# A change to a kernel

A Trainium2 kernel in Tile for eight cores. Each change is traced through the code before it is run; then its result is given, and at the end why.

## The inputs

From the reference program:

~~~python
kernel_name = 'mk_conv_preact_d2_conv_nchw64_ce596e'
_drawn_inputs = setup_float32
def setup_float32(seed: int = 0):
    np.random.seed(seed)
    _w = jnp.asarray
    def _rec_inputs():
        import jax
        import jax.numpy as jnp
        _gk = jax.random.key(0)
        x = 1.508e-05 + 1 * jax.random.normal(jax.random.fold_in(_gk, 1), (16, 64, 256, 256), jnp.float32)
        return x
    x = _rec_inputs()
    def _L0_conv_setup():
        import jax, jax.numpy as jnp
        import numpy as np
        from jax import lax
        EPS = 1e-08
        def _depthwise_sobel(x):
            c = x.shape[1]
            kx = jnp.array([[-1.0, 0.0, 1.0], [-2.0, 0.0, 2.0], [-1.0, 0.0, 1.0]], dtype=x.dtype)
            ky = jnp.array([[1.0, 2.0, 1.0], [0.0, 0.0, 0.0], [-1.0, -2.0, -1.0]], dtype=x.dtype)
            wx = jnp.tile(kx[None, None], (c, 1, 1, 1))
            wy = jnp.tile(ky[None, None], (c, 1, 1, 1))
            dn = lax.conv_dimension_numbers(x.shape, wx.shape, ('NCHW', 'OIHW', 'NCHW'))
            gx = lax.conv_general_dilated(x, wx, window_strides=(1, 1), padding='SAME', dimension_numbers=dn, feature_group_count=c)
            gy = lax.conv_general_dilated(x, wy, window_strides=(1, 1), padding='SAME', dimension_numbers=dn, feature_group_count=c)
            return jnp.sqrt(gx * gx + gy * gy + EPS)
        key = jax.random.key(0)
        x = jax.random.normal(key, (16, 64, 256, 256), dtype=jnp.float32)
        return {'x': x}
    _L0_conv_all = _L0_conv_setup()
    _L0_conv_in = {k: v for k, v in _L0_conv_all.items() if k in ()}
    del _L0_conv_all
    def _L1_conv_setup():
        import jax, jax.numpy as jnp
        import numpy as np
        NC = 64
        B, H, W = (32, 128, 128)
        key = jax.random.key(0)
        kx, = jax.random.split(key, 1)
        x = jax.random.normal(kx, (B, NC, H, W), dtype=jnp.float32)
        exp_param = jnp.eye(NC, dtype=jnp.float32)[:, :, None, None]
        bias = jnp.zeros((NC, 1, 1), dtype=jnp.float32)
        return {'x': x, 'exp_param': exp_param, 'bias': bias}
    _L1_conv_all = _L1_conv_setup()
    _L1_conv_in = {k: v for k, v in _L1_conv_all.items() if k in ('exp_param', 'bias', )}
    del _L1_conv_all
    return {
        "x": x,
        "L1_conv_exp_param": _L1_conv_in["exp_param"],
        "L1_conv_bias": _L1_conv_in["bias"],
    }
def setup_float32(seed=0):
    import zlib
    import numpy as np
    out = dict(_drawn_inputs(seed))
    spreads = {'L1_conv_bias': (0.0, 0.419)}
    factors = {}
    for name, (base, spread) in spreads.items():
        noise = np.random.default_rng([zlib.crc32(name.encode()), seed]).standard_normal(out[name].shape)
        drawn = base * np.exp(spread * noise) if base else spread * noise
        out[name] = jnp.asarray(drawn.astype(out[name].dtype))
    for name, factor in factors.items():
        out[name] = (out[name] * factor).astype(out[name].dtype)
    return out
def setup_inputs():
    return {k: jnp.asarray(v).astype(jnp.bfloat16) for k, v in setup_float32(0).items()}
~~~

## The kernel

This version passes the check below.

~~~python
import contextlib
import math
import numpy as np
import concourse.bass as bass
import concourse.tile as tile
from concourse import mybir
from concourse.libnrt import get_dma_mask_from_physical, logical_to_physical_core_id
BF = mybir.dt.bfloat16
F32 = mybir.dt.float32
AF = mybir.ActivationFunctionType
ALU = mybir.AluOpType
NB = 16
C = 64
W = 256
RPC = 32
HR = 16
WP = W + 2
NPX = HR * W
CH = 2048
NCH = NPX // CH
ND = 3
NG = 4
NX = 4
DEPTH = 3
GROUPS = [list(range(8))]
def input_shard_spec():
    return {}
def _tables():
    ident = np.eye(128, dtype=np.float32)
    ch = np.arange(128) % C
    grp = (ch[:, None] // 2 == ch[None, :] // 2).astype(np.float32) / 32.0
    flags = np.ones((8, 128, 2), dtype=np.float32)
    flags[0, :64, 0] = 0.0
    flags[7, 64:, 1] = 0.0
    return ident, grp, flags
def _credit_signals():
    table = [()] * 128
    for base in range(0, 128, 8):
        zero = logical_to_physical_core_id(base, 0)
        to = []
        for q in range(1, 8):
            one = logical_to_physical_core_id(base + q, 0)
            mask = get_dma_mask_from_physical(zero, one)
            engines = [e for e in range(16) if mask >> e & 1]
            to.append((one, engines[q % len(engines)]))
        table[zero] = tuple(to)
    return tuple(table)
def kernel(tc: tile.TileContext, ins: dict, outs: list) -> None:
    nc = tc.nc
    x = ins["x"]
    out = outs[0]
    ident_np, grp_np, flags_np = _tables()
    signals = _credit_signals()
    ident_d = nc.inline_tensor(ident_np, name="ident_tab")
    grp_d = nc.inline_tensor(grp_np, name="grp_tab")
    flags_d = nc.inline_tensor(flags_np, name="flags_tab")
    pid = nc.sync.partition_id()
    row0 = nc.sync.snap(pid * RPC)
    rtop = nc.sync.snap((pid * RPC + 255) % 256)
    rbot = nc.sync.snap((pid * RPC + RPC) % 256)
    with contextlib.ExitStack() as es:
        cp = es.enter_context(tc.sbuf_pool(name="const", bufs=1))
        wp = es.enter_context(tc.sbuf_pool(name="wp", bufs=3))
        yp = es.enter_context(tc.sbuf_pool(name="yp", bufs=2))
        x1p = es.enter_context(tc.sbuf_pool(name="x1p", bufs=4))
        sp = es.enter_context(tc.sbuf_pool(name="small", bufs=3))
        lp = es.enter_context(tc.sbuf_pool(name="land", bufs=1))
        pp = es.enter_context(tc.psum_pool(name="pp", bufs=3))
        ps = es.enter_context(tc.psum_pool(name="ps", bufs=2))
        xbs = [lp.tile([128, HR + 2, WP], BF, name="xt%d" % k) for k in range(NX)]
        stage = lp.tile([128, HR + 2, WP], BF, name="stage")
        lands = [lp.tile([128, 7, CH], BF, name="land%d" % k) for k in range(ND)]
        gaths = [lp.tile([128, 8, 4], F32, name="gath%d" % k) for k in range(NG)]
        shared = [t[:] for t in (*lands, *gaths, *xbs)]
        nsems = NB + 2 + 2 * NB * NCH - ND + 2 * NX
        cc = es.enter_context(tc.collective(replica_groups=GROUPS, shared_outs=shared, sems=nsems))
        es.enter_context(tc.manual_schedule())
        xsems, xcreds = cc.sems[:NX], cc.sems[NX : 2 * NX]
        sems = iter(cc.sems[2 * NX :])
        xts = {}
        def load(i):
            xt = xbs[i % NX]
            nc.sync.dma_start(out=xt[0:64, 1:18, 1:257], in_=x[i, :, bass.ds(row0, 17), :])
            nc.sync.dma_start(out=xt[64:128, 0:17, 1:257], in_=x[i, :, bass.ds(row0 + 15, 17), :])
            nc.sync.dma_start(out=xt[0:64, 0:1, 1:257], in_=x[i, :, bass.ds(rtop, 1), :])
            nc.sync.dma_start(out=xt[64:128, 17:18, 1:257], in_=x[i, :, bass.ds(rbot, 1), :])
            xts[i] = xt
        def load_static(dst, i, r):
            lo, hi = RPC * r, RPC * r + RPC
            a = 1 if r == 0 else 0
            nc.sync.dma_start(out=dst[0:64, a:18, 1:257], in_=x[i, :, lo - 1 + a : lo + 17, :])
            b = 17 if r == 7 else 18
            nc.sync.dma_start(out=dst[64:128, 0:b, 1:257], in_=x[i, :, lo + 15 : lo + 15 + b, :])
        def load_late(i):
            xt = xbs[i % NX]
            xsem, xcred = xsems[i % NX], xcreds[i % NX]
            for arm in tc.SwitchCoreId([mybir.EngineType.Pool, mybir.EngineType.SP], n=128):
                r = arm.logical % 8
                base = arm.logical - r
                one = logical_to_physical_core_id(base + 1, arm.node_id_4)
                zero = logical_to_physical_core_id(base, arm.node_id_4)
                if r == 0:
                    cc.remote_sem_update(
                        xcred, pid=one % 8, routing_id=arm.pa.rid,
                        dma_engine_mask=get_dma_mask_from_physical(arm.pa.phys, one), release=[xt[:]],
                    )
                    inc = bin(get_dma_mask_from_physical(one, zero)).count("1")
                    cc.wait_inc(xsem, inc, acquire=[xt[:]])
                    continue
                load_static(xt, i, r)
                if r == 1:
                    load_static(stage, i, 0)
                    inc = bin(get_dma_mask_from_physical(zero, one)).count("1")
                    cc.wait_inc(xcred, inc, block_collective=True)
                    cc.remote_dma(
                        xt[:], stage[:], remote_sem=xsem, pid=zero % 8, routing_id=arm.pa.rid,
                        dma_engine_mask=get_dma_mask_from_physical(arm.pa.phys, zero),
                    )
                else:
                    cc.wait_entry_barrier(synchronizes=[xt[:]])
            xts[i] = xt
        idf = cp.tile([128, 128], F32, name="idf")
        grp = cp.tile([128, 128], F32, name="grp")
        fl = cp.tile([128, 2], F32, name="fl")
        ebd = cp.tile([128, 128], BF, name="ebd")
        bias_b = cp.tile([128, 1], BF, name="bias_b")
        bias = cp.tile([128, 1], F32, name="bias")
        nfl = cp.tile([128, 2], F32, name="nfl")
        zer = cp.tile([128, HR + 2, 2], BF, name="zer")
        eps8 = cp.tile([128, 1], F32, name="eps8")
        eps5 = cp.tile([128, 1], F32, name="eps5")
        lnt = cp.tile([128, 1], F32, name="lnt")
        warm = cp.tile([128, 512], BF, name="warm")
        wt = {v: cp.tile([128, 128], BF, name="w%d" % int(v + 2)) for v in (1.0, 2.0, -1.0, -2.0)}
        dts = [cp.tile([128, HR, WP], BF, name="d%d" % k) for k in range(2)]
        nc.scalar.dma_start(out=idf[:], in_=ident_d[:, :])
        load(0)
        nc.scalar.dma_start(out=grp[:], in_=grp_d[:, :])
        nc.sync.dma_start(out=fl[:], in_=flags_d[bass.ds(pid, 1), :, :].rearrange("a p f -> (a p) f"))
        nc.vector.memset(ebd[:], 0.0)
        e2 = ins["L1_conv_exp_param"].rearrange("i j a b -> i (j a b)")
        bi = ins["L1_conv_bias"].rearrange("c a b -> c (a b)")
        for h in range(2):
            nc.scalar.dma_start(out=bias_b[h * 64 : h * 64 + 64, :], in_=bi)
            nc.scalar.dma_start(out=ebd[h * 64 : h * 64 + 64, h * 64 : h * 64 + 64], in_=e2)
        nc.vector.memset(zer[:], 0.0)
        nc.vector.memset(stage[:, 0, :], 0.0)
        nc.vector.memset(stage[:, :, 0:258:257], 0.0)
        nc.vector.memset(eps8[:], 1e-8)
        nc.vector.memset(eps5[:], 1e-5)
        nc.vector.memset(lnt[:], math.log(0.1))
        for k in range(2):
            nc.vector.memset(dts[k][:, :, 0:258:257], 0.0)
        for v in wt:
            nc.vector.tensor_scalar(out=wt[v][:], in0=idf[:], scalar1=v, scalar2=None, op0=ALU.mult)
        nc.vector.tensor_scalar(out=nfl[:], in0=fl[:], scalar1=-1.0, scalar2=1.0, op0=ALU.mult, op1=ALU.add)
        nc.vector.tensor_copy(out=bias[:], in_=bias_b[:])
        nex = [0]
        def exchange(st):
            gath = gaths[nex[0] % NG]
            nex[0] += 1
            sem = next(sems)
            inc = cc.remote_dma_broadcast_einops(gath[:], st[:], remote_sem=sem, repeat="R p f -> S p R f")
            cc.wait_inc(sem, inc, acquire=[gath[:]])
            return gath
        def totals(gath, k):
            tot = ps.tile([128, 8, 2], F32, name="sm", tag="sm")
            nc.tensor.matmul(tot[:], grp[:], gath[:, :, k : k + 2], start=True, stop=True)
            return tot
        def moments(tot, sc):
            nc.vector.tensor_reduce(
                out=sc[:, 0:2], in_=tot[:].rearrange("p r f -> p f r"), axis=mybir.AxisListType.X, op=ALU.add
            )
            nc.vector.scalar_tensor_tensor(
                out=sc[:, 2:3], in0=sc[:, 0:1], scalar=sc[:, 0:1], in1=sc[:, 1:2], op0=ALU.mult, op1=ALU.subtract
            )
        def pack(bn, st, k):
            nc.vector.bn_aggr(out=st[:, k : k + 2], in_=bn[:])
            nc.vector.scalar_tensor_tensor(
                out=st[:, k + 1 : k + 2], in0=st[:, k : k + 1], scalar=st[:, k : k + 1], in1=st[:, k + 1 : k + 2],
                op0=ALU.mult, op1=ALU.add,
            )
        ps_of, sqs, bn1s, bn2s, g1, g2, scs, x1s, sc2s, exs, lss, t1s, t2s = {}, {}, {}, {}, {}, {}, {}, {}, {}, {}, {}, {}, {}
        def stats1(i, k):
            if k == 0:
                bn1s[i] = sp.tile([128, 8, 6], F32, name="bn1")
            nc.vector.bn_stats(out=bn1s[i][:, k, :], in_=xts[i][:, 1 + 2 * k : 3 + 2 * k, 1:257])
        def d_main(i, eng, r0=1, r1=15):
            xt, d = xts[i], dts[i % 2]
            eng.tensor_tensor(out=d[:, r0:r1, 1:257], in0=xt[:, r0:r1, 1:257], in1=xt[:, r0 + 2 : r1 + 2, 1:257], op=ALU.subtract)
        def tot1(i):
            t1s[i] = totals(g1.pop(i), 2)
        def head1(i):
            xt, d = xts[i], dts[i % 2]
            sc = sp.tile([128, 8], F32, name="sc1")
            moments(t1s.pop(i), sc)
            nc.vector.tensor_scalar(out=sc[:, 5:7], in0=nfl[:], scalar1=sc[:, 0:1], scalar2=None, op0=ALU.mult)
            nc.vector.tensor_scalar(out=xt[:, :, 0:258:257], in0=zer[:], scalar1=sc[:, 0:1], scalar2=None, op0=ALU.add)
            nc.vector.tensor_scalar(out=xt[:, 0, 1:257], in0=xt[:, 0, 1:257], scalar1=fl[:, 0:1], scalar2=sc[:, 5:6], op0=ALU.mult, op1=ALU.add)
            nc.vector.tensor_scalar(out=xt[:, 17, 1:257], in0=xt[:, 17, 1:257], scalar1=fl[:, 1:2], scalar2=sc[:, 6:7], op0=ALU.mult, op1=ALU.add)
            nc.vector.tensor_tensor(out=d[:, 0:16:15, 1:257], in0=xt[:, 0:16:15, 1:257], in1=xt[:, 2:18:15, 1:257], op=ALU.subtract)
            nc.vector.tensor_scalar(out=sc[:, 3:4], in0=sc[:, 2:3], scalar1=-1.0, scalar2=1e-5, op0=ALU.mult, op1=ALU.add)
            nc.vector.reciprocal(out=sc[:, 4:5], in_=sc[:, 3:4])
            scs[i] = sc
        def conv(i, k):
            xt, d = xts[i], dts[i % 2]
            p = pp.tile([128, 1024], F32, name="p", tag="p")
            r = 2 * k
            gx, gy = p[:, 0:512], p[:, 512:1024]
            taps = [
                (gx, 1.0, xt[:, r : r + 2, 2:258], True, False),
                (gx, 1.0, xt[:, r + 2 : r + 4, 2:258], False, False),
                (gy, 1.0, d[:, r : r + 2, 0:256], True, False),
                (gy, 1.0, d[:, r : r + 2, 2:258], False, False),
                (gy, 2.0, d[:, r : r + 2, 1:257], False, True),
                (gx, 2.0, xt[:, r + 1 : r + 3, 2:258], False, False),
                (gx, -1.0, xt[:, r : r + 2, 0:256], False, False),
                (gx, -1.0, xt[:, r + 2 : r + 4, 0:256], False, False),
                (gx, -2.0, xt[:, r + 1 : r + 3, 0:256], False, True),
            ]
            for o, w, src, st, sp_ in taps:
                nc.tensor.matmul(o, wt[w][:], src, start=st, stop=sp_)
            ps_of[i, k] = p
        def square(i, k):
            sq = wp.tile([128, 1024], BF, name="sq")
            nc.scalar.activation(out=sq[:], in_=ps_of.pop((i, k))[:], func=AF.Square)
            sqs[i, k] = sq
        def add(i, k):
            sq = sqs.pop((i, k))
            if k == 0:
                x1s[i] = x1p.tile([128, NPX], BF, name="x1")
                bn2s[i] = sp.tile([128, 8, 6], F32, name="bn2")
            nc.vector.tensor_tensor(out=x1s[i][:, k * 512 : k * 512 + 512], in0=sq[:, 0:512], in1=sq[:, 512:1024], op=ALU.add)
        def mag_ln(i, q):
            ls = wp.tile([128, 1024], F32, name="ls", bufs=2)
            s = x1s[i][:, q * 1024 : q * 1024 + 1024]
            nc.scalar.activation(out=ls[:], in_=s, func=AF.Ln, scale=scs[i][:, 4:5], bias=eps8[:])
            lss[i, q] = ls
        def mag_exp(i, q):
            nc.scalar.activation(out=x1s[i][:, q * 1024 : q * 1024 + 1024], in_=lss.pop((i, q))[:], func=AF.Exp, scale=0.5)
        def x1_pair(i, q):
            s = x1s[i][:, q * 1024 : q * 1024 + 1024]
            s3 = s.rearrange("p (r w) -> p r w", w=W)
            nc.vector.tensor_tensor(out=s3, in0=s3, in1=xts[i][:, 1 + 4 * q : 5 + 4 * q, 1:257], op=ALU.add)
        def stats2(i, k):
            nc.vector.bn_stats(out=bn2s[i][:, k, :], in_=x1s[i][:, k * 512 : k * 512 + 512])
        def front_end(i):
            st = sp.tile([128, 4], F32, name="st")
            if not (0 <= i < NB - 2):
                nc.vector.memset(st[:], 0.0)
            if i >= 0:
                pack(bn2s.pop(i), st, 0)
            if i + 2 < NB:
                pack(bn1s.pop(i + 2), st, 2)
            g2[i] = g1[i + 2] = exchange(st)
        def tot2(i):
            t2s[i] = totals(g2.pop(i), 0)
        def back_moments(i):
            sc2s[i] = sp.tile([128, 8], F32, name="sc2")
            moments(t2s.pop(i), sc2s[i])
        def back_scales(i):
            sc = sc2s[i]
            nc.scalar.activation(out=sc[:, 4:5], in_=sc[:, 2:3], func=AF.Ln, scale=-1.0, bias=eps5[:])
            nc.scalar.activation(out=sc[:, 7:8], in_=sc[:, 4:5], func=AF.Exp, scale=0.5, bias=lnt[:])
            nc.scalar.activation(out=sc[:, 6:7], in_=sc[:, 4:5], func=AF.Exp, scale=-0.5)
        def back_shift(i):
            sc = sc2s[i]
            nc.vector.tensor_tensor(out=sc[:, 1:2], in0=sc[:, 7:8], in1=sc[:, 0:1], op=ALU.subtract)
        ys = {}
        def back_y(i, q):
            sc = sc2s[i]
            y = yp.tile([128, 1024], BF, name="y")
            x1c = x1s[i][:, q * 1024 : q * 1024 + 1024]
            nc.vector.tensor_scalar(out=y[:], in0=x1c, scalar1=sc[:, 1:2], scalar2=sc[:, 7:8], op0=ALU.add, op1=ALU.max)
            ys[i, q] = y
        def back_bias(i, q):
            x1c = x1s[i][:, q * 1024 : q * 1024 + 1024]
            nc.vector.tensor_scalar(out=x1c, in0=x1c, scalar1=bias[:], scalar2=None, op0=ALU.add)
        def back_ln(i, q):
            y = ys[i, q]
            nc.scalar.activation(out=y[:], in_=y[:], func=AF.Ln, scale=sc2s[i][:, 6:7])
        def back_mm(i, q):
            y = ys.pop((i, q))
            p = pp.tile([128, 1024], F32, name="p", tag="p")
            for a in (0, 512):
                nc.tensor.matmul(p[:, a : a + 512], ebd[:], y[:, a : a + 512], start=True, stop=True)
            ps_of[i, q, "b"] = p
        def back_exp(i, q):
            ex = wp.tile([128, 1024], BF, name="ex")
            nc.scalar.activation(out=ex[:], in_=ps_of.pop((i, q, "b"))[:], func=AF.Exp)
            exs[i, q] = ex
        def back_o(i, q):
            x1c = x1s[i][:, q * 1024 : q * 1024 + 1024]
            nc.vector.tensor_tensor(out=x1c, in0=exs.pop((i, q))[:], in1=x1c, op=ALU.add)
        out_v = out.rearrange("b c (R q r) w -> b q c R (r w)", R=8, q=4)
        nsend = [0]
        done = {}
        def send(i, c):
            o = x1s[i][:, c * CH : (c + 1) * CH]
            n = nsend[0]
            nsend[0] += 1
            land = lands[n % ND]
            sem = next(sems)
            credit = None
            if n >= ND:
                credit = next(sems)
                cc.remote_sem_update_broadcast(credit, signals=signals, release=[land[:]])
            for arm in tc.SwitchCoreId([mybir.EngineType.Pool, mybir.EngineType.SP], n=128):
                r = arm.logical % 8
                base = arm.logical - r
                if credit is not None:
                    cc.wait_inc(credit, 1, block_collective=True)
                if r:
                    tgt = logical_to_physical_core_id(base, arm.node_id_4)
                    cc.remote_dma(
                        land[:, r - 1, :], o, remote_sem=sem, pid=tgt % 8, routing_id=arm.pa.rid,
                        dma_engine_mask=get_dma_mask_from_physical(arm.pa.phys, tgt),
                    )
                    continue
                me = arm.pa.phys
                inc = 0
                for q in range(1, 8):
                    src = logical_to_physical_core_id(base + q, arm.node_id_4)
                    inc += bin(get_dma_mask_from_physical(src, me)).count("1")
                cc.wait_inc(sem, inc, acquire=[land[:]])
                stores = []
                for h in range(2):
                    stores.append(nc.sync.dma_start(out=out_v[i, h * 2 + c, :, 0, :], in_=o[h * 64 : h * 64 + 64, :]))
                for p0 in range(0, 128, 32):
                    h, c0 = p0 // 64, p0 % 64
                    stores.append(nc.sync.dma_start(out=out_v[i, h * 2 + c, c0 : c0 + 32, 1:8, :], in_=land[p0 : p0 + 32, :, :]))
                for one in stores:
                    mine = done.setdefault(base, [])
                    if len(mine) >= DEPTH:
                        tc.add_manual_dep(
                            one.ins, mine[-DEPTH].ins.name,
                            mybir.DependencyInfo(mybir.DependencyClass.Sync, mybir.DependencyReason.DATA),
                            reason="few stores queued",
                        )
                    mine.append(one)
        nc.scalar.preload_act_table_set("natural_log_exp_and_others")
        load(1)
        nc.vector.memset(warm[:], 0.0)
        for _ in range(6):
            p = pp.tile([128, 1024], F32, name="p", tag="p")
            for a in (0, 512):
                nc.tensor.matmul(p[:, a : a + 512], wt[1.0][:], warm[:], start=True, stop=True)
        d_main(0, nc.gpsimd, 1, 9)
        for k in range(8):
            stats1(0, k)
        front_end(-2)
        d_main(0, nc.vector, 9, 15)
        load(2)
        for k in range(3):
            stats1(1, k)
        tot1(0)
        head1(0)
        for k in range(3, 8):
            stats1(1, k)
        plan = []
        def at(key, fn, *args):
            plan.append((key, len(plan), fn, args))
        at(0.5, front_end, -1)
        for i in range(NB):
            t = 8 * i
            first = i == 0
            for k in range(8):
                at(t + k, conv, i, k)
                at(t + k + (0.9 if first else 1.0), square, i, k)
                at(t + k + (0.95 if first else 2.0), add, i, k)
                if i + 2 < NB:
                    at(t + k + (0.98 if first else 0.9), stats1, i + 2, k)
            for q in range(4):
                at(t + 2 * q + (1.96 if first else 3.1), mag_ln, i, q)
                at(t + 2 * q + (1.96 if first else 4.1), mag_exp, i, q)
                at(t + 2 * q + (1.97 if first else 5.1), x1_pair, i, q)
                at(t + 2 * q + (1.97 if first else 5.2), stats2, i, 2 * q)
                at(t + 2 * q + (1.97 if first else 5.3 if q == 3 else 6.1), stats2, i, 2 * q + 1)
            at(t + (8.2 if first else 11.7), front_end, i)
            if i + 1 < NB:
                at(t + 5.95, tot1, i + 1)
                at(t + 6.4, head1, i + 1)
                at(t + 1.0, d_main, i + 1, nc.gpsimd)
            if i + 3 < NB:
                at(t + 3.75, load if i + 3 < NX else load_late, i + 3)
            if first:
                start, step, lat = 11.4, 0.5, (0.0, 0.1, 0.1, 0.6, 0.8, 1.1)
                pre = (-0.4, -0.3, -0.2, -0.1)
            else:
                start, step, lat = t + 14 + 2 * (i > 3), 2, (-0.5, 0.15, 0.05, 0.95, 1.3, 2.05)
                pre = (-1.8, -1.5, -1.1, -0.7)
            for dt, fn in zip(pre, (tot2, back_moments, back_scales, back_shift)):
                at(start + dt, fn, i)
            for q in range(4):
                for dt, fn in zip(lat, (back_y, back_bias, back_ln, back_mm, back_exp, back_o)):
                    at(start + step * q + dt, fn, i, q)
            for c in range(NCH):
                at(start + step * (2 * c + 1) + lat[5] + 0.05, send, i, c)
        for _, _, fn, args in sorted(plan, key=lambda one: one[:2]):
            fn(*args)
~~~

## The check

Each version is built for the chip and then run in the instruction-level simulator with its race detector on. The run must end, and the outputs must be finite and agree with the reference within bounds. A version can fail by a data race, a semaphore race, a deadlock, NaN or inf, wrong values, a read of memory that it has not written, or a refusal by the build. The simulator fills memory that was never written with NaN and refuses most reads of bytes that still belong to an earlier tile. Tile gives a tile its slot at its first write; tiles of one tag take their slots in the order in which the code first writes them, while other ready work may be reordered; a deadlock over slots is found when the kernel is built.

## Change 1, to the kernel above

~~~diff
--- before.py
+++ after.py
@@ -22,6 +22,7 @@
 NG = 4
 NX = 4
 DEPTH = 3
+HALVES = ((0, 0), (NB - 1, NCH - 1))
 GROUPS = [list(range(8))]
 def input_shard_spec():
     return {}
@@ -72,18 +73,28 @@
         lands = [lp.tile([128, 7, CH], BF, name="land%d" % k) for k in range(ND)]
         gaths = [lp.tile([128, 8, 4], F32, name="gath%d" % k) for k in range(NG)]
         shared = [t[:] for t in (*lands, *gaths, *xbs)]
-        nsems = NB + 2 + 2 * NB * NCH - ND + 2 * NX
+        nsems = NB + 2 + 2 * NB * NCH - ND + 2 * NX + len(HALVES)
         cc = es.enter_context(tc.collective(replica_groups=GROUPS, shared_outs=shared, sems=nsems))
         es.enter_context(tc.manual_schedule())
         xsems, xcreds = cc.sems[:NX], cc.sems[NX : 2 * NX]
         sems = iter(cc.sems[2 * NX :])
         xts = {}
-        def load(i):
+        def load(i, behind=None):
             xt = xbs[i % NX]
-            nc.sync.dma_start(out=xt[0:64, 1:18, 1:257], in_=x[i, :, bass.ds(row0, 17), :])
-            nc.sync.dma_start(out=xt[64:128, 0:17, 1:257], in_=x[i, :, bass.ds(row0 + 15, 17), :])
-            nc.sync.dma_start(out=xt[0:64, 0:1, 1:257], in_=x[i, :, bass.ds(rtop, 1), :])
-            nc.sync.dma_start(out=xt[64:128, 17:18, 1:257], in_=x[i, :, bass.ds(rbot, 1), :])
+            cut = (0, 8, 17) if i == 0 else (0, 17)
+            dmas = []
+            for a, b in zip(cut, cut[1:]):
+                dmas.append(nc.sync.dma_start(out=xt[0:64, 1 + a : 1 + b, 1:257], in_=x[i, :, bass.ds(row0 + a, b - a), :]))
+                dmas.append(nc.sync.dma_start(out=xt[64:128, 1 + a : b + (b < 17), 1:257], in_=x[i, :, bass.ds(row0 + 16 + a, b - a - (b == 17)), :]))
+            dmas.append(nc.sync.dma_start(out=xt[0:64, 0:1, 1:257], in_=x[i, :, bass.ds(rtop, 1), :]))
+            dmas.append(nc.sync.dma_start(out=xt[64:128, 0:1, 1:257], in_=x[i, :, bass.ds(row0 + 15, 1), :]))
+            dmas.append(nc.sync.dma_start(out=xt[64:128, 17:18, 1:257], in_=x[i, :, bass.ds(rbot, 1), :]))
+            if behind is not None:
+                tc.add_manual_dep(
+                    dmas[0].ins, behind.ins.name,
+                    mybir.DependencyInfo(mybir.DependencyClass.Sync, mybir.DependencyReason.DATA),
+                    reason="the exchange goes first",
+                )
             xts[i] = xt
         def load_static(dst, i, r):
             lo, hi = RPC * r, RPC * r + RPC
@@ -176,7 +187,7 @@
             )
         def pack(bn, st, k):
             nc.vector.bn_aggr(out=st[:, k : k + 2], in_=bn[:])
-            nc.vector.scalar_tensor_tensor(
+            return nc.vector.scalar_tensor_tensor(
                 out=st[:, k + 1 : k + 2], in0=st[:, k : k + 1], scalar=st[:, k : k + 1], in1=st[:, k + 1 : k + 2],
                 op0=ALU.mult, op1=ALU.add,
             )
@@ -250,9 +261,11 @@
                 nc.vector.memset(st[:], 0.0)
             if i >= 0:
                 pack(bn2s.pop(i), st, 0)
+            last = None
             if i + 2 < NB:
-                pack(bn1s.pop(i + 2), st, 2)
+                last = pack(bn1s.pop(i + 2), st, 2)
             g2[i] = g1[i + 2] = exchange(st)
+            return last
         def tot2(i):
             t2s[i] = totals(g2.pop(i), 0)
         def back_moments(i):
@@ -293,16 +306,14 @@
             x1c = x1s[i][:, q * 1024 : q * 1024 + 1024]
             nc.vector.tensor_tensor(out=x1c, in0=exs.pop((i, q))[:], in1=x1c, op=ALU.add)
         out_v = out.rearrange("b c (R q r) w -> b q c R (r w)", R=8, q=4)
-        nsend = [0]
         done = {}
-        def send(i, c):
-            o = x1s[i][:, c * CH : (c + 1) * CH]
-            n = nsend[0]
-            nsend[0] += 1
+        def send(i, c, a=0, b=CH):
+            n = i * NCH + c
+            o = x1s[i][:, c * CH + a : c * CH + b]
             land = lands[n % ND]
             sem = next(sems)
             credit = None
-            if n >= ND:
+            if n >= ND and a == 0:
                 credit = next(sems)
                 cc.remote_sem_update_broadcast(credit, signals=signals, release=[land[:]])
             for arm in tc.SwitchCoreId([mybir.EngineType.Pool, mybir.EngineType.SP], n=128):
@@ -313,7 +324,7 @@
                 if r:
                     tgt = logical_to_physical_core_id(base, arm.node_id_4)
                     cc.remote_dma(
-                        land[:, r - 1, :], o, remote_sem=sem, pid=tgt % 8, routing_id=arm.pa.rid,
+                        land[:, r - 1, a:b], o, remote_sem=sem, pid=tgt % 8, routing_id=arm.pa.rid,
                         dma_engine_mask=get_dma_mask_from_physical(arm.pa.phys, tgt),
                     )
                     continue
@@ -322,13 +333,13 @@
                 for q in range(1, 8):
                     src = logical_to_physical_core_id(base + q, arm.node_id_4)
                     inc += bin(get_dma_mask_from_physical(src, me)).count("1")
-                cc.wait_inc(sem, inc, acquire=[land[:]])
+                cc.wait_inc(sem, inc, acquire=[land[:, :, a:b]])
                 stores = []
                 for h in range(2):
-                    stores.append(nc.sync.dma_start(out=out_v[i, h * 2 + c, :, 0, :], in_=o[h * 64 : h * 64 + 64, :]))
+                    stores.append(nc.sync.dma_start(out=out_v[i, h * 2 + c, :, 0, a:b], in_=o[h * 64 : h * 64 + 64, :]))
                 for p0 in range(0, 128, 32):
                     h, c0 = p0 // 64, p0 % 64
-                    stores.append(nc.sync.dma_start(out=out_v[i, h * 2 + c, c0 : c0 + 32, 1:8, :], in_=land[p0 : p0 + 32, :, :]))
+                    stores.append(nc.sync.dma_start(out=out_v[i, h * 2 + c, c0 : c0 + 32, 1:8, a:b], in_=land[p0 : p0 + 32, :, a:b]))
                 for one in stores:
                     mine = done.setdefault(base, [])
                     if len(mine) >= DEPTH:
@@ -348,9 +359,9 @@
         d_main(0, nc.gpsimd, 1, 9)
         for k in range(8):
             stats1(0, k)
-        front_end(-2)
+        packed = front_end(-2)
         d_main(0, nc.vector, 9, 15)
-        load(2)
+        load(2, packed)
         for k in range(3):
             stats1(1, k)
         tot1(0)
@@ -363,38 +374,45 @@
         at(0.5, front_end, -1)
         for i in range(NB):
             t = 8 * i
-            first = i == 0
+            first, final = i == 0, i == NB - 1
             for k in range(8):
                 at(t + k, conv, i, k)
-                at(t + k + (0.9 if first else 1.0), square, i, k)
-                at(t + k + (0.95 if first else 2.0), add, i, k)
+                at(t + k + 1.0, square, i, k)
+                at(t + k + (1.05 if (first or final) and k == 7 else 1.3 if first else 2.0), add, i, k)
                 if i + 2 < NB:
-                    at(t + k + (0.98 if first else 0.9), stats1, i + 2, k)
+                    at(t + k + (0.6 if first else 0.9), stats1, i + 2, k)
             for q in range(4):
-                at(t + 2 * q + (1.96 if first else 3.1), mag_ln, i, q)
-                at(t + 2 * q + (1.96 if first else 4.1), mag_exp, i, q)
-                at(t + 2 * q + (1.97 if first else 5.1), x1_pair, i, q)
-                at(t + 2 * q + (1.97 if first else 5.2), stats2, i, 2 * q)
-                at(t + 2 * q + (1.97 if first else 5.3 if q == 3 else 6.1), stats2, i, 2 * q + 1)
-            at(t + (8.2 if first else 11.7), front_end, i)
+                if first or final:
+                    ks = (8.1, 8.1, 8.15, 8.2, 8.2) if q == 3 else [2 * q + v for v in (3.05, 3.06, 3.6, 3.65, 3.65)]
+                else:
+                    ks = [2 * q + v for v in (3.1, 4.1, 5.1, 5.2, 5.3 if q == 3 else 6.1)]
+                for u, fn, args in zip(
+                    ks, (mag_ln, mag_exp, x1_pair, stats2, stats2), ((i, q), (i, q), (i, q), (i, 2 * q), (i, 2 * q + 1))
+                ):
+                    at(t + u, fn, *args)
+            at(t + (8.25 if first or final else 11.7), front_end, i)
             if i + 1 < NB:
                 at(t + 5.95, tot1, i + 1)
                 at(t + 6.4, head1, i + 1)
                 at(t + 1.0, d_main, i + 1, nc.gpsimd)
             if i + 3 < NB:
                 at(t + 3.75, load if i + 3 < NX else load_late, i + 3)
-            if first:
-                start, step, lat = 11.4, 0.5, (0.0, 0.1, 0.1, 0.6, 0.8, 1.1)
+            if first or final:
+                start, steps, lat = t + 11.4, (0.0, 0.05, 1.5, 1.55), (0.0, 0.3, 0.1, 0.2, 0.3, 0.4)
                 pre = (-0.4, -0.3, -0.2, -0.1)
             else:
-                start, step, lat = t + 14 + 2 * (i > 3), 2, (-0.5, 0.15, 0.05, 0.95, 1.3, 2.05)
+                start, steps, lat = t + (16 if i < NB - 2 else 14), (0, 2, 4, 6), (-0.5, 0.15, 0.05, 0.95, 1.3, 2.05)
                 pre = (-1.8, -1.5, -1.1, -0.7)
             for dt, fn in zip(pre, (tot2, back_moments, back_scales, back_shift)):
                 at(start + dt, fn, i)
             for q in range(4):
                 for dt, fn in zip(lat, (back_y, back_bias, back_ln, back_mm, back_exp, back_o)):
-                    at(start + step * q + dt, fn, i, q)
-            for c in range(NCH):
-                at(start + step * (2 * c + 1) + lat[5] + 0.05, send, i, c)
+                    at(start + steps[q] + dt, fn, i, q)
+                u = start + steps[q] + lat[5] + 0.02
+                c = q // 2
+                if (i, c) in HALVES:
+                    at(u, send, i, c, q % 2 * 1024, q % 2 * 1024 + 1024)
+                elif q % 2:
+                    at(u, send, i, c)
         for _, _, fn, args in sorted(plan, key=lambda one: one[:2]):
             fn(*args)
~~~

### Trace

1. The diff, hunk by hunk.
 - `HALVES` names chunks (0,0) and (15,1); `nsems` grows by 2.
 - `load` splits its DMAs (two pieces for i == 0, row 0 of the upper half apart) and takes an optional dependency.
 - `pack` and `front_end` return an instruction.
 - `send` takes columns `a:b`, numbers n as `i * NCH + c`, and takes a credit only when `a == 0`.
 - `load(2, packed)` waits for a Vector instruction.
 - The plan gets new keys for i = 0, i = 15, i = 14 and i = 1 to 3, and the sends of images 4 to 13 come 0.03 earlier. This affects tags `y`, `p`, `ex`, `sq`, `ls`, `sm` and slots of `lands` and `gaths`.

2. Semaphore count. NCH = 4096 / 2048 = 2. Exchanges run from -2 to 15, so 18. Chunks number 32, two of them halved, so 34 send semaphores. Credits are for n = 3 to 31 with `a == 0`, so 29. With 8 for xt, 18 + 34 + 29 + 8 = 89. The formula gives 16 + 2 + 64 - 3 + 8 + 2 = 89. It fits exactly.

3. `load` rows. The old lower half put image row row0 + j in tile row 1 + j, 17 rows. The pieces (0,8) and (8,17) fill tile rows 1:9 and 9:18 from row0 and row0 + 8. The old upper half put row0 + 15 + j in tile row j. Now piece (0,8) fills 1:9 from row0 + 16, 8 rows; piece (8,17) fills 9:17 from row0 + 24, with 9 - 1 = 8 rows. Uncut, it is 1:17 from row0 + 16, 16 rows. Row 0 comes from row0 + 15 and row 17 from `rbot`. With row0 = 224 the last row read is 255. Every byte has a writer, and shapes agree.

4. The new dependency. `front_end(-2)` has i + 2 = 0, so `last` is the second instruction of `pack`. `tc.add_manual_dep(dmas[0].ins, behind.ins.name, ...)` keeps the argument order of the stores: later instruction first. The pack and the VectorE work ahead of it need only what is written earlier, such as `load(0)`, and `load(2)` is issued afterwards. No cycle follows.

5. Order within image 0. add(0,k) is at k + 1.3, add(0,7) at 8.05 after square(0,7) at 8.0. mag_ln is at 3.05, 5.05, 7.05, 8.1; the adds needed are at 2.3, 4.3, 6.3, 8.05. x1_pair precedes stats2, the last at 8.2, then front_end(0) at 8.25. stats1(2,7) is at 7.6, so bn1s[2] is complete. Image 15 has adds at t + k + 2.0: add 1 at 3.0 before 3.05, add 3 at 5.0 before 5.05, add 5 at 7.0 before 7.05, add 6 at 8.0 and add 7 at 8.05 before 8.1. Nothing is popped before it exists.

6. Back end of 0 and 15. Relative to start + steps[q]: y 0, ln 0.1, mm 0.2, bias and exp 0.3, o 0.4, send 0.42. back_bias overwrites x1c after back_y has read it, and o follows both bias and exp. Send of (0,0) first half is at 11.82 after o(0,0) at 11.80; second half 11.87 after 11.85. (15,0) goes whole at 131.87. (15,1) goes at 133.32 and 133.37. Columns c * CH + a for q = 2 are 2048:3072, exactly what o(15,2) wrote.

7. Do the sends still run in the order of n? Image 14 starts at 126: its sends are at 130.07 (n = 28) and 134.07 (n = 29). Image 15 sends n = 30 at 131.87 and n = 31 at 133.32. So the order is 28, 30, 31, 29. Slots are 1, 0, 1, 2. Per slot the order is 27 then 30, 28 then 31, 26 then 29, still increasing. `next(sems)` is drawn in program order, equal on all cores. Each credit releases its own `land[:]` after the earlier stores. No credit needs a later send, so the inversion closes.

8. Half sends. For n = 31 the first half's credit releases the whole land, and the second half writes columns 1024:2048, disjoint from 0:1024 being stored. Each half has its own semaphore and `acquire=[land[:, :, a:b]]`. For n = 0 no earlier tenant exists; credit n = 3 on slot 0 releases all of it, both halves' stores included. On a sender, the second half follows the first one's `block_collective` wait. No write precedes the release.

9. Are `gaths` reused too early? Exchange n uses slot n % 4. A sender of front_end(i) has consumed the gather of front_end(i-2), as tot1(i) feeds conv(i). The receiver sent that after its conv(i-2), which follows tot2(i-4) on TensorE; the Trainium skill's TensorE page says matmuls complete in program order. tot2(1) moved from 20.2 to 22.2, still before conv(3,0) at 24. tot2(14) at 124.2 and tot2(15) at 131.0 only read newer slots. It holds.

10. PSUM tag `p`, 3 slots. At 11.65: conv(1,3), mm(0,0), mm(0,1), so 3. At 126.95: conv(15,6), mm(13,3), mm(14,0), so 3; square(15,6) at 127.0 was added before conv(15,7). At 133.15: mm(14,3), mm(15,2), mm(15,3), so 3. Tag `ex` peaks at 3 with (14,2), (15,0), (15,1) and again with (14,3), (15,2), (15,3). `ls` holds at most 2 and `sm` at most 2.

11. Tag `y`, 2 slots. y(15,0) at 131.40, y(15,1) at 131.45, y(14,3) at 131.50, while mm(15,0), the last reader of y(15,0), is at 131.60. Three are wanted. Does it lock? VectorE stops at back_y(14,3) until mm(15,0) has read. That needs ln(15,0) on ScalarE at 131.5, whose inputs y(15,0) and back_scales(15) come earlier. ScalarE before it holds exp(14,2) at 131.3, fed by mm(14,2) at 130.95. mm(15,0) takes a `p` slot freed by earlier ScalarE work. None waits for VectorE work behind back_y(14,3). Afterwards y(15,2) takes the slot of y(15,1) after mm(15,1), and y(15,3) that of y(14,3) after mm(14,3) at 132.95, which needs only ln(14,3) at 132.05. First writes stay in code order, and the ready work on other engines can move. No cycle exists, only a stall.

12. Lifetimes elsewhere. x1(i) ends by t + 24.07 and x1(i+4) starts at t + 34. load_late(4) at 11.75 follows x1_pair(0,3) at 8.15. sc2 holds at most three.

13. Weighing. The riskiest new access is y(14,3), allocated ahead of the release of y(15,0); it closes because mm(15,0) depends on nothing queued behind it on VectorE. How `manual_schedule` treats such an allocation is not printed, which leaves a residual chance of a slot deadlock at build. Next is the uncredited second half of n = 31, closed by `release=[land[:]]`. The forecast is a pass.

Verdict before the run: it passes the check (chance of passing: 77 in 100).

### Result

The version passed the check.

## Why change 1 passed

A near version read memory that it had not written, or went out of bounds:

~~~text
concourse.bass_interp.WorkerFailure: Worker process crashed during simulation: 4 (exit code 1), 6 (exit code 1)
Worker 4 raised RuntimeError: Attempt to read data for sbuf tensor x1_283 (id: 43) accessed memory that's partially uninitialized
(The other workers' errors are in this exception's `raised`, and on stderr.)
~~~

From that version to this one:

~~~diff
--- before.py
+++ after.py
@@ -379,5 +379,5 @@
                 at(t + k, conv, i, k)
                 at(t + k + 1.0, square, i, k)
-                at(t + k + (1.3 if first else 1.05 if final and k == 7 else 2.0), add, i, k)
+                at(t + k + (1.05 if (first or final) and k == 7 else 1.3 if first else 2.0), add, i, k)
                 if i + 2 < NB:
                     at(t + k + (0.6 if first else 0.9), stats1, i + 2, k)
~~~

The place where it could most easily have broken is the last chunk of image 0. `mag_ln(0,3)` is placed at 8.1 and reads columns 3072:4096 of `x1s[0]`. `add(0,6)` at 7.3 writes 3072:3584, and `add(0,7)` must write 3584:4096 before 8.1. `(1.05 if (first or final) and k == 7 else 1.3 if first else 2.0)` places it at 7 + 1.05 = 8.05, after `square(0,7)` at 8.0.

The near version's condition tests `first` first, so image 0's k = 7 gets 1.3 and lands at 8.3. That is after `mag_ln` and `mag_exp` at 8.1, `x1_pair` at 8.15, `stats2` at 8.2 and `front_end(0)` at 8.25. The Ln then reads a slice of 1024 columns whose lower half alone is written, which fits the "partially uninitialized" read of `x1_283`; the message names no instruction, but in the emitted order `mag_ln(0,3)` alone reads those columns before any write, since `mag_exp(0,3)` then writes them. Image 15 gets t + 8.05 in both versions.

The deciding rule comes from the code and the check: `sorted(plan, ...)` emits calls by key, so a reader emitted ahead of the first writer of its bytes, in a slot that no earlier tile has used, finds memory never written, and the simulator refuses a read such as this Ln's.

On a chip. No chip run of this version is shown, and a pass in the simulator leaves that open.

The trace in hindsight. Step 5 decided it: it sets `add(0,7)` at 8.05 against `mag_ln` at 8.1, the margin that the near version loses. The recounts agree: 89 semaphores in step 2, send order 28, 30, 31, 29 in step 7, and three wanted slots of tag `y` in step 11. The doubt left in step 13, how `manual_schedule` treats `back_y(14,3)` ahead of the release of `y(15,0)`, rested on unprinted lines; the result settles that the build finds no slot deadlock and that the halved sends raise no race in the simulator. Step 13 ranked that slot as riskiest, whereas the neighbouring failure lay in the key order of step 5.

To carry over. When a change edits the sort keys of a hand-ordered plan, compute for the first, a middle and the last image the key of the last writer of each chunk and of its first reader. Check nested conditionals for which branch wins at the final index.
